# A change to a kernel

A Trainium2 kernel in raw Bass. Each change is traced through the code before it is run; then its result is given, and at the end why.

## The inputs

From the reference program:

~~~python
kernel_name = 'mk_perceiver_d1_seqx_r2_a6c956'
~~~

The reference program's inputs, by name, type and shape:

~~~text
x: float32 [8, 64, 512]
ctx_1024: float32 [8, 1601, 512]
L0_xattn_Wq: float32 [512, 512]
L0_xattn_bq: float32 [512]
L0_xattn_Wk: float32 [512, 512]
L0_xattn_bk: float32 [512]
L0_xattn_Wv: float32 [512, 512]
L0_xattn_bv: float32 [512]
L0_xattn_ln_gamma: float32 [512]
L0_xattn_ln_beta: float32 [512]
L0_attn_q_weight: float32 [512, 16, 32]
L0_attn_v_weight: float32 [512, 16, 32]
L0_attn_out_w: float32 [512, 512]
L0_attn_out_b: float32 [512]
L0_ffn_w_q: float32 [512, 512]
L0_ffn_w_k: float32 [512, 512]
L0_ffn_w_gate: float32 [512, 64]
L0_ffn_value_experts: float32 [8, 8, 512, 64]
L0_ffn_output_experts: float32 [8, 8, 64, 512]
~~~

## The kernel

This version passes the check below. Parts that the changes do not touch are left out, as marked.

~~~python
from contextlib import ExitStack
from math import sqrt
import concourse.bass as bass
from concourse import mybir
F32 = mybir.dt.float32
F32R = mybir.dt.float32r
BF16 = mybir.dt.bfloat16
ALU = mybir.AluOpType
ACT = mybir.ActivationFunctionType
AX_X = mybir.AxisListType.X
P = 128
MASKED = -1e30
LN_EPS = 1e-5
def perceiver_block(nc, a, out):
    B, S, D = a["x"].shape
    T = a["ctx_1024"].shape[1]
    N = B * S
    KC = D // P
    NT = N // P
    ROWS = 4
    CH = T // (P * ROWS)
    REM = T - CH * P * ROWS
    NSLOT = CH * ROWS + 1
    H1 = 16
    D1 = D // H1
    H2 = 8
    D2 = D // H2
    NE = 8
    NG = S // 16
    INV1 = 1.0 / sqrt(D1)
    SCALE2 = float(D2) ** -0.5
    NADD = NSLOT - 1
    SUMMED = [ROWS * c + ROWS - 1 for c in range(CH)] + [NADD]
    assert (N, D, KC, NT, CH, NG) == (512, 512, 4, 4, 3, 4) and 0 < REM < P
    with ExitStack() as ctx:
        def sb(name, shape, dt=F32):
            return ctx.enter_context(nc.sbuf_tensor(name, shape, dt))
        def sem(name):
            return ctx.enter_context(nc.semaphore(name))
# ... lines 40 to 43 left out
        xn = sb("xn", [P, NT, D])
        qT = sb("qT", [P, KC, N])
        g32 = sb("g32", [P, KC, D])
        mb = sb("mb", [P, KC, D])
        wk = sb("wk", [P, KC, D])
        kv = sb("kv", [P, B, D])
        sx = sb("sx", [P, B, D])
        wvh = sb("wvh", [P, KC, D], F32R)
        wvl = sb("wvl", [P, KC, D], F32R)
# ... lines 53 to 60 left out
        ident = sb("ident", [P, P])
# ... lines 62 to 64 left out
        sqb = sb("sqb", [P, NG, H1])
        causal = sb("causal", [P, 4 * P], BF16)
        neghalf = sb("neghalf", [P, P], F32R)
        cb = sb("cb", [P, KC, P])
        scol = sb("scol", [P, KC, B])
        ones = sb("ones", [P, 1])
        expo = sb("expo", [P, NT])
        stats = sb("stats", [P, NT, 6])
        mv = sb("mv", [P, NT, 2])
        vareps = sb("vareps", [P, NT])
        rstd = sb("rstd", [P, NT])
        negmax = sb("negmax", [P, 2, 4])
        rz = sb("rz", [P, 2, 4])
# ... lines 78 to 81 left out
        rv = psum_tmp[0:B, :]
        tmp = raw[:, 9:11, :]
        wg_raw = raw[:, 8, :].rearrange("p (k n) -> p k n", n=P)
        wg_hi = hi[:, 8, :].rearrange("p (k n) -> p k n", n=P)
        wg_lo = lo[:, 8, :].rearrange("p (k n) -> p k n", n=P)
        sxf = sx[:, :, :].rearrange("p b d -> p (b d)")
        vv = sxf[:, 0:NG * H1 * (D1 + 1)].rearrange("p (g h e) -> p g h e", g=NG, h=H1)
        vals = sxf[:, 0:NT * H2 * (D2 + 1)].rearrange("p (i h e) -> p i h e", i=NT, h=H2)
        ering = sxf[:, 2112:2112 + 2 * D].rearrange("p (r n) -> p r n", r=2)
        gateT = sxf[:, 3136:3136 + N]
        gsc = raw[:, 11, :].rearrange("p (r n) -> p r n", r=2)
        gates = gsc[:, 0, :]
        gsel = gsc[:, 1, :]
# ... lines 95 to 97 left out
        bank = [ctx.enter_context(nc.psum_tensor(f"bank{n}", [P, 512], F32)) for n in range(8)]
# ... lines 99 to 110 left out
        gram_mm, g_act, g_dve, gt_mm, gh_done, gl_done = (sem(s) for s in ("gram_mm", "g_act", "g_dve", "gt_mm", "gh_done", "gl_done"))
        m_mm, m_done, kv_mm, kv_done = (sem(s) for s in ("m_mm", "m_done", "kv_mm", "kv_done"))
        s_mm, s_done, r_mm, rk_done, rv_done, r2_mm, r2_tmp, r2_even, r2_done = (
            sem(s) for s in ("s_mm", "s_done", "r_mm", "rk_done", "rv_done", "r2_mm", "r2_tmp", "r2_even", "r2_done"))
        att_mm, y_done, xb_done, z_done, x1_done, ob_done = (
            sem(s) for s in ("att_mm", "y_done", "xb_done", "z_done", "x1_done", "ob_done"))
        qq_done, qq_hi, qq_lo, vv_mm, vv_done, vv_one = (sem(s) for s in ("qq_done", "qq_hi", "qq_lo", "vv_mm", "vv_done", "vv_one"))
        d_mm, d_exp, d_kept, sqb_mm, sqb_done, sv_mm, sv_rz, sv_done = (
            sem(s) for s in ("d_mm", "d_exp", "d_kept", "sqb_mm", "sqb_done", "sv_mm", "sv_rz", "sv_done"))
        lg_mm, mx_done, nm_done, e_done, eT_mm, eT_done, pv_mm, rz_done, pv_done = (
            sem(s) for s in ("lg_mm", "mx_done", "nm_done", "e_done", "eT_mm", "eT_done", "pv_mm", "rz_done", "pv_done"))
        pT_mm, pT_hi, pT_lo, op_mm, x2_done = (sem(s) for s in ("pT_mm", "pT_hi", "pT_lo", "op_mm", "x2_done"))
        k_done, wg_hi_done, wg_lo_done, gl_mm, gT_done, gl2_mm, ge_done, g_step, gm_done = (
# ... lines 124 to 130 left out
        def blocks(w):
            return w.rearrange("(k p) n -> p k n", p=P)
        def half(h):
            return slice(4 * h, 4 * h + 4)
        def chunk(c):
            return (slice(ROWS * c, ROWS * c + ROWS), P) if c < CH else (slice(CH * ROWS, CH * ROWS + 1), REM)
        def gram_cols(m):
            return min(m, KC - 2) * P
        def near_out(p):
            return bank[4 + p % 4][:, 0:2 * NG * (D1 + 1)]
        def three(pe, dst, wh, wl, xh, xl, first, last):
            pe.matmul(dst, wh, xh, start=first, stop=False)
            pe.matmul(dst, wh, xl, start=False, stop=False)
            return pe.matmul(dst, wl, xh, start=False, stop=last)
        @block.sync
        def _(sp):
            sp.dma_start(xres[:, :, :], a["x"].rearrange("b s d -> (b s) d").rearrange("(i p) d -> p i d", p=P)).then_inc(ld_x, 16)
            sp.dma_start(mb[:, :, :], blocks(a["WqT"])).then_inc(ld_wq, 16)
            sp.dma_start(bq[:, :], a["bq"].rearrange("(k p) -> p k", p=P), allow_slow_non_contiguous=True).then_inc(ld_bq, 16)
            def load_ctx(b, c):
                r, k = chunk(c)
                if c < CH:
                    src = a["ctx_1024"][b, c * P * ROWS:(c + 1) * P * ROWS, :].rearrange("(p r) d -> p r d", r=ROWS)
                else:
                    src = a["ctx_1024"][b, CH * P * ROWS:T, :].rearrange("p (r d) -> p r d", r=1)
                sp.dma_start(raw[0:k, r, :], src).then_inc(ld_ctx[c], 16)
            for c in (3, 0, 1, 2):
                load_ctx(0, c)
            sp.dma_start(kv[:, 0:4, :], blocks(a["qw"])).then_inc(ld_qv, 16)
            sp.dma_start(kv[:, 4:8, :], blocks(a["vw"])).then_inc(ld_qv, 16)
            sp.dma_start(wv_raw, blocks(a["WvT"])).then_inc(ld_wv, 16)
            sp.dma_start(wk[:, :, :], blocks(a["WkT"])).then_inc(ld_wk, 16)
            for t, name in ((gamma, "gamma"), (beta, "beta"), (out_b, "out_b")):
                sp.dma_start(t[:, :], a[name].rearrange("(o d) -> o d", o=1).broadcast_to([P, D])).then_inc(ld_par, 16)
            sp.dma_start(bv8[:, :], a["bv"].rearrange("(o d) -> o d", o=1).broadcast_to([B, D])).then_inc(ld_par, 16)
            with sp.Fori(1, B) as b:
                for c in range(CH + 1):
# ... lines 168 to 209 left out
        def _(pool):
            pool.memset(ident[:, :], 0.0).then_inc(consts, 1)
            pool.memset(identb[:, :], 0.0).then_inc(consts, 1)
            pool.memset(headmask[:, :], 1.0).then_inc(consts, 1)
            pool.memset(samepos[:, :], 0.0).then_inc(consts, 1)
            pool.memset(causal[:, :], 0.0).then_inc(consts, 1)
            pool.memset(ones[:, :], 1.0).then_inc(consts, 1)
            pool.memset(expo[:, :], -0.5).then_inc(consts, 1)
            pool.memset(neghalf[:, :].bitcast(F32), -0.5).then_inc(consts, 1)
            tie4 = tie[:, :].rearrange("p (g e) -> p g e", e=NE)
            for e in range(NE):
                pool.memset(tie4[:, :, e], float(NE - e)).then_inc(consts, 1)
            pool.wait_ge(consts, 8 + NE)
            for m in (ident, identb):
# ... lines 224 to 226 left out
            pool.affine_select(out=hm, in_=hm, compare_op=ALU.is_ge, fill=0.0, base=0,
                               pattern=[[-D1, 4], [0, D1]], channel_multiplier=1).then_inc(consts, 1)
            pool.wait_ge(consts, 11 + NE)
            pool.affine_select(out=hm, in_=hm, compare_op=ALU.is_ge, fill=0.0, base=D1 - 1,
                               pattern=[[D1, 4], [0, D1]], channel_multiplier=-1).then_inc(consts, 1)
            def rstd_of(n, i):
                pool.wait_ge(s_var[n], i + 1)
                pool.tensor_tensor(rstd[:, i:i + 1], vareps[:, i:i + 1], expo[:, 0:1], ALU.pow).then_inc(s_rstd[n], 1)
# ... lines 235 to 275 left out
            def mask_heads(b):
                pool.wait_ge(r2_tmp, b + 1)
                kvb = kv[:, b, :].rearrange("p (k n) -> p k n", n=P)
                pool.tensor_tensor(kvb, kvb, headmask[:, :].unsqueeze(1).broadcast_to([P, KC, P]), ALU.mult).then_inc(r2_even, 1)
            mask_heads(0)
            mask_heads(2)
# ... lines 282 to 289 left out
            rstd_of(2, 2)
            rstd_of(2, 3)
            for i in range(NT):
                pool.wait_ge(s_norm[2], i + 1)
                pool.tensor_tensor(xres[:, i, :], xres[:, i, :], out_b[:, :], ALU.add).then_inc(ob_done, 1)
            pool.wait_ge(r2_mm, B)
            pool.memset(vv[:, :, :, D1:D1 + 1], 1.0).then_inc(vv_one, 1)
            pool.wait_ge(r2_mm, B)
            pool.wait_ge(ld_rows, 48)
            pool.memset(wg_raw[:, :, H2 * NE:P], 0.0).then_inc(wg_hi_done, 1)
            for i in range(NT):
                rstd_of(3, i)
            pool.wait_ge(sv_mm, H1 // 2)
            pool.memset(vals[:, :, :, :], 0.0).then_inc(v_zero, 1)
            pool.wait_ge(v_zero, 1)
            pool.memset(vals[:, :, :, D2:D2 + 1], 1.0).then_inc(v_zero, 1)
            def add_values(e):
                for i in range(NT):
                    pool.wait_ge(v_gated, e * NT + i + 1)
                    v = vals[:, i, :, 0:D2]
                    pool.tensor_tensor(v, v, tmp[:, i % 2, :].rearrange("p (h k) -> p h k", k=D2), ALU.add).then_inc(v_added, 1)
# ... lines 311 to 313 left out
        def _(act):
            def xT_high(n):
                for k in range(KC):
                    act.wait_ge(xT_mm, KC * n + k + 1)
                    act.activation(gh[:, k, :], bank[k][:, :], ACT.Copy).then_inc(xT_hi, 1)
            act.wait_ge(ld_wq, 16)
            act.activation(wvh[:, :, :], mb[:, :, :], ACT.Copy).then_inc(w_hi, 1)
            xT_high(0)
            def ctx_high(b, c, first):
                r, k = chunk(c)
                act.wait_ge(ld_ctx[c], b * 16 + 16)
                if not first:
                    act.wait_ge(gram_mm, b * 4 + c - 3)
                act.activation(hi[0:k, r, :], raw[0:k, r, :], ACT.Copy).then_inc(ctx_hi, 1)
            def g_high(b, first):
                act.wait_ge(gram_mm, b * 4 + 4)
                if not first:
                    act.wait_ge(gl_done, b * 5)
                    act.wait_ge(gt_mm, b)
                act.activation(g32[:, 0, :], bank[0][:, :], ACT.Copy).then_inc(g_act, 1)
                act.activation(g32[:, 1, P:D], bank[1][:, P:D], ACT.Copy).then_inc(g_act, 1)
            def gh_high(b, first):
# ... lines 336 to 347 left out
            def m_copy(b):
                for m in range(KC):
                    act.wait_ge(m_mm, b * 4 + m + 1)
                    act.activation(mb[:, m, :], bank[5 + m % 2][:, :], ACT.Copy).then_inc(m_done, 1)
# ... lines 352 to 372 left out
            act.wait_ge(s_mm, 1)
            act.activation(scol[:, :, :], bank[0][:, 0:KC * B].rearrange("p (k b) -> p k b", b=B), ACT.Copy).then_inc(s_done, 1)
            m_copy(B - 1)
            act.wait_ge(r_mm, 1)
            act.activation(rk, bank[1][0:B, :], ACT.Copy).then_inc(rk_done, 1)
            def w_high(n, slot, count):
                act.wait_ge(ld_w[slot], 16 * count)
                act.activation(hi[:, half(slot), :], raw[:, half(slot), :], ACT.Copy).then_inc(w_hi, 1)
            w_high(W_Q1, 0, 1)
            w_high(W_OUT, 1, 1)
            xT_high(1)
            def regroup(t):
                return t.rearrange("p (g t q) -> p t g q", t=P // 16, q=16)
            for k in range(KC):
                act.wait_ge(q_mm, KC + k + 1)
                act.activation(regroup(qT[:, k, :]), bank[4 + k][:, :].rearrange("p (t g q) -> p t g q", g=NG, q=16),
                               ACT.Copy).then_inc(q_done, 1)
                act.activation(regroup(xn[:, k, :]), bank[4 + k][:, :].rearrange("p (t g q) -> p t g q", g=NG, q=16),
                               ACT.Square).then_inc(qq_done, 1)
                act.wait_ge(qq_done, k + 1)
                act.activation(wvh[:, k, :], xn[:, k, :], ACT.Copy).then_inc(qq_hi, 1)
            act.wait_ge(sqb_mm, 1)
            act.activation(sqb[:, :, :], bank[4][:, 0:NG * H1].rearrange("p (g h) -> p g h", h=H1), ACT.Copy,
                           scale=-INV1).then_inc(sqb_done, 1)
            act.wait_ge(sqb_done, 1)
            def nearness(h):
                act.wait_ge(d_mm, h // 2 + 1)
                if h >= 8:
                    act.wait_ge(sv_mm, h // 2 - 3)
                for g in range(NG):
                    cols = slice(g * P, (g + 1) * P)
                    act.activation(kv[:, h % 8, cols], bank[h % 4][:, cols], ACT.Exp,
                                   bias=sqb[:, g, h:h + 1], scale=2.0 * INV1).then_inc(d_exp, 1)
            for h in range(H1):
                nearness(h)
            def exps(u):
                act.wait_ge(nm_done, u + 1)
                if u >= 2:
                    act.wait_ge(eT_mm, u - 1)
                for s in range(4):
                    act.activation(ering[:, u % 2, s * P:(s + 1) * P], bank[u % 2][:, s * P:(s + 1) * P], ACT.Exp,
                                   bias=negmax[:, u % 2, s:s + 1], scale=1.0).then_inc(e_done, 1)
            w_high(W_Q2, 0, 2)
            for k in range(KC):
                act.wait_ge(pT_mm, k + 1)
                act.activation(wvh[:, k, :].rearrange("p (t g q) -> p g t q", g=NG, q=16),
                               bank[k][:, :].rearrange("p (g t q) -> p g t q", g=NG, q=16), ACT.Copy).then_inc(pT_hi, 1)
            act.wait_ge(op_mm, NT)
            w_high(W_K2, 1, 2)
            act.wait_ge(ld_wg, 16)
            act.wait_ge(wg_hi_done, 1)
            act.activation(wg_hi, wg_raw, ACT.Copy).then_inc(wg_hi_done, 1)
            xT_high(2)
            for k in range(KC):
                act.wait_ge(q_mm, 2 * KC + k + 1)
                act.activation(qT[:, k, :], bank[4 + k][:, :], ACT.Copy, scale=SCALE2).then_inc(q_done, 1)
            w_high(W_VE, 0, 3)
            act.wait_ge(gl_mm, 1)
            act.activation(gateT[0:H2 * NE, :], bank[4][0:H2 * NE, :], ACT.Copy).then_inc(gT_done, 1)
            act.wait_ge(gl2_mm, 1)
            act.activation(gates, bank[5][:, 0:NT * H2 * NE], ACT.Exp, scale=-1.0).then_inc(ge_done, 1)
            for u in range(8):
                exps(u)
            w_high(W_VE + 1, 1, 3)
            def expert_high(slot, count, used):
                act.wait_ge(ld_w[slot], count)
                act.wait_ge(used[0], used[1])
                act.activation(hi[:, half(slot), :], raw[:, half(slot), :], ACT.Copy).then_inc(w_hi, 1)
            with act.Fori(1, NE // 2) as j:
                for s in range(2):
# ... lines 443 to 445 left out
            def oT_high(e, buf):
                for k in range(KC):
                    act.wait_ge(oT_mm, e * 4 + k + 1)
                    act.activation(buf[:, k, :], bank[4 + k][:, :], ACT.Copy).then_inc(oT_hi, 1)
            oT_high(0, wvh)
            oT_high(1, gh)
# ... lines 452 to 459 left out
        def _(pe):
            def value_query_products():
                pe.wait_ge(ld_qv, 32)
                pe.wait_ge(q_done, KC)
                for c in range(KC):
                    for k in range(KC):
                        cols = slice(c * P, (c + 1) * P)
                        mm = pe.matmul(bank[7][:, cols], kv[:, k, cols], kv[:, 4 + k, cols], start=(k == 0), stop=(k == KC - 1))
                mm.then_inc(c_mm, 1)
            def transposes(n):
                for i in range(NT):
                    pe.wait_ge(s_norm[(0, 2, 3)[n]], i + 1)
                    for k in range(KC):
                        mm = pe.transpose(bank[k][:, i * P:(i + 1) * P], xn[:, i, k * P:(k + 1) * P], ident[:, :])
                        if i == NT - 1:
                            mm.then_inc(xT_mm, 1)
            def project(wh, wl, banks, n):
                for c in range(KC):
                    for k in range(KC):
                        if c == 0:
                            pe.wait_ge(xT_lo, KC * n + k + 1)
                        cols = slice(c * P, (c + 1) * P)
                        mm = three(pe, bank[banks + c][:, :], wh[:, k, cols], wl[:, k, cols],
                                   gh[:, k, :], gl[:, k, :], k == 0, k == KC - 1)
                    mm.then_inc(q_mm, 1)
# ... lines 485 to 507 left out
            def g_transposes(b, first):
                pe.wait_ge(g_act, b * 2 + 2)
                pe.wait_ge(g_dve, b + 1)
                if first:
                    pe.wait_ge(q_done, KC)
                else:
                    pe.wait_ge(gl_done, b * 5)
                for n in range(1, KC):
                    pe.transpose(bank[3][:, (n - 1) * P:n * P], g32[:, 0, n * P:(n + 1) * P], ident[:, :])
                for n in range(2, KC):
                    mm = pe.transpose(bank[4][:, (n - 2) * P:(n - 1) * P], g32[:, 1, n * P:(n + 1) * P], ident[:, :])
                mm.then_inc(gt_mm, 1)
# ... lines 520 to 559 left out
            def sum_rows(n, w):
                for k in range(KC):
                    mm = pe.matmul(bank[n][0:B, :], scol[:, k, :], w[:, k, :], start=(k == 0), stop=(k == KC - 1))
                mm.then_inc(r_mm, 1)
            def v_rows():
                pe.wait_ge(g_dve, B)
                pe.wait_ge(ld_wv2, 16)
                sum_rows(2, g32)
            sum_rows(1, wk)
            kv_of(B - 1, False, v_rows)
            def rank2(b):
                if b == 0:
                    pe.wait_ge(ld_rows, 48)
                    pe.wait_ge(ld_bvrow, 16)
                if b >= 2:
                    pe.wait_ge(r2_tmp, b - 1)
                for c in range(KC):
                    cols = slice(c * P, (c + 1) * P)
                    mm = pe.matmul(bank[3 + b % 2][:, cols], a2[:, b, cols], b2[:, b, cols], start=True, stop=True)
                mm.then_inc(r2_mm, 1)
            def attend(i):
                if i == 2:
                    pe.wait_ge(kv_done, B)
                pe.wait_ge(r2_even, i + 1)
                pe.wait_ge(r2_done, i + 1)
                for b in (2 * i, 2 * i + 1):
                    for c in range(KC):
                        cols = slice(c * P, (c + 1) * P)
                        p0 = S * (b % 2)
                        mm = pe.matmul(bank[(5, 6, 7, 4)[i]][p0:p0 + S, cols], qT[:, c, b * S:(b + 1) * S], kv[:, b, cols],
                                       start=True, stop=True)
                mm.then_inc(att_mm, 1)
# ... lines 592 to 599 left out
            for g in range(NG):
                for c in range(KC):
                    pe.wait_ge(q_done, KC + c + 1)
                    mm = pe.matmul(bank[g][:, c * P:(c + 1) * P], qT[:, c, g * P:(g + 1) * P], cb[:, c, :], start=True, stop=True)
                mm.then_inc(vv_mm, 1)
            for c in range(KC):
                pe.wait_ge(qq_done, c + 1)
                for g in range(NG):
                    mm = pe.matmul(bank[4][:, g * H1 + 4 * c:g * H1 + 4 * c + 4], xn[:, c, g * P:(g + 1) * P],
                                   headmask[:, :].rearrange("p (h d) -> p h d", d=D1)[:, :, 0], start=True, stop=True)
            mm.then_inc(sqb_mm, 1)
            def distances(p):
                heads = (2 * p, 2 * p + 1)
                c = p // 2
                if p == 0:
                    pe.wait_ge(vv_done, NG)
                if p % 2 == 0:
                    pe.wait_ge(qq_lo, c + 1)
                if p >= 2:
                    pe.wait_ge(d_exp, 8 * (p - 1))
                for h in heads:
                    j = slice(D1 * (h % 4), D1 * (h % 4) + D1)
                    pe.matmul(bank[h % 4][:, :], neghalf[j, :], wvh[j, c, :], start=True, stop=False)
                for h in heads:
                    j = slice(D1 * (h % 4), D1 * (h % 4) + D1)
                    pe.matmul(bank[h % 4][:, :], neghalf[j, :], wvl[j, c, :], start=False, stop=False)
                for g in range(NG):
                    cols = slice(g * P, (g + 1) * P)
                    for h in heads:
                        q = qT[D1 * (h % 4):D1 * (h % 4) + D1, c, cols]
                        mm = pe.matmul(bank[h % 4][:, cols], q, q, start=False, stop=(g == NG - 1))
                mm.then_inc(d_mm, 1)
            def near_values(p):
                if p == 0:
                    pe.wait_ge(vv_one, 1)
                    pe.wait_ge(sqb_done, 1)
                if p >= 4:
                    pe.wait_ge(sv_done, p - 3)
                o = near_out(p).rearrange("p (n e) -> p n e", e=D1 + 1)
                for h in (2 * p, 2 * p + 1):
                    pe.wait_ge(d_kept, h + 1)
                    for g in range(NG):
                        mm = pe.matmul(o[:, (h % 2) * NG + g, :], kv[:, h % 8, g * P:(g + 1) * P], vv[:, g, h, :],
                                       start=True, stop=True)
                mm.then_inc(sv_mm, 1)
            distances(0)
            for p in range(1, H1 // 2):
                distances(p)
                near_values(p - 1)
            near_values(H1 // 2 - 1)
            def transpose_e(u):
                pe.wait_ge(e_done, 4 * (u + 1))
                if u >= 2:
                    pe.wait_ge(eT_done, u - 1)
                for s in range(4):
                    mm = pe.transpose(bank[2 + u % 2][:, s * P:(s + 1) * P], ering[:, u % 2, s * P:(s + 1) * P], ident[:, :])
                mm.then_inc(eT_mm, 1)
            def weigh(u, eT, values, d):
                pe.wait_ge(eT_done, 8)
                if u >= 4:
                    pe.wait_ge(pv_done, u - 3)
                for s in range(4):
                    mm = pe.matmul(bank[4 + u % 4][:, s * (d + 1):(s + 1) * (d + 1)], eT[:, s * P:(s + 1) * P], values(s),
                                   start=True, stop=True)
                mm.then_inc(pv_mm, 1)
            pe.wait_ge(sv_done, H1 // 2)
            for k in range(KC):
                for g in range(NG):
                    mm = pe.transpose(bank[k][:, g * P:(g + 1) * P], mb[:, g, k * P:(k + 1) * P], ident[:, :])
                mm.then_inc(pT_mm, 1)
            for i in range(NT):
                for k in range(KC):
                    if i == 0:
                        pe.wait_ge(pT_lo, k + 1)
                        pe.wait_ge(w_lo, 4)
                    rows = slice(i * P, (i + 1) * P)
                    mm = three(pe, bank[4 + i][:, :], wvh[:, k, rows], wvl[:, k, rows], hi[:, 4 + k, :], lo[:, 4 + k, :],
                               k == 0, k == KC - 1)
                mm.then_inc(op_mm, 1)
            pe.wait_ge(pT_lo, KC)
            transposes(2)
            pe.wait_ge(w_lo, 5)
# ... lines 682 to 713 left out
            def value_products(e, slot, first):
                pe.wait_ge(w_lo, e + 7)
                for i in range(NT):
                    if first:
                        pe.wait_ge(ge_done, 1)
                    else:
                        pe.wait_ge(v_gated, e * NT + i - 3)
                    for k in range(KC):
                        rows = slice(i * P, (i + 1) * P)
                        mm = three(pe, bank[4 + i][:, :], gh[:, k, rows], gl[:, k, rows], hi[:, 4 * slot + k, :],
                                   lo[:, 4 * slot + k, :], k == 0, k == KC - 1)
                    mm.then_inc(v_mm, 1)
# ... lines 726 to 737 left out
            def gated_T(e):
                pe.wait_ge(og_done, e * NT + NT)
                for k in range(KC):
                    if not isinstance(e, int) or e:
                        pe.wait_ge(oT_lo, e * 4 + k - 3)
                    for i in range(NT):
                        mm = pe.transpose(bank[4 + k][:, i * P:(i + 1) * P], xn[:, i, k * P:(k + 1) * P], ident[:, :])
                    mm.then_inc(oT_mm, 1)
# ... lines 746 to 770 left out
        def _(dve):
            def norm_front(n, i):
                src = xn if n == 1 else xres
                dve.bn_stats(stats[:, i, :], src[:, i, :]).then_inc(s_stats[n], 1)
                dve.wait_ge(s_stats[n], i + 1)
                dve.bn_aggr(mv[:, i, :], stats[:, i, :]).then_inc(s_aggr[n], 1)
                dve.wait_ge(s_aggr[n], i + 1)
                dve.tensor_scalar(vareps[:, i:i + 1], mv[:, i, 1:2], LN_EPS, None, ALU.add).then_inc(s_var[n], 1)
            def norm_back(n, i):
                src = xn if n == 1 else xres
                dve.wait_ge(s_rstd[n], i + 1)
                dve.tensor_scalar(xn[:, i, :], src[:, i, :], mv[:, i, 0:1], rstd[:, i:i + 1],
                                  ALU.subtract, ALU.mult).then_inc(s_norm[n], 1)
            def xT_low(n):
                for k in range(KC):
                    dve.wait_ge(xT_hi, KC * n + k + 1)
                    dve.tensor_tensor(gl[:, k, :], bank[k][:, :], gh[:, k, :].bitcast(F32), ALU.subtract).then_inc(xT_lo, 1)
# ... lines 788 to 796 left out
            def query_copy(k):
                dve.wait_ge(q_mm, k + 1)
                dve.tensor_scalar(qT[:, k, :], bank[4 + k][:, :], bq[:, k:k + 1], INV1, ALU.add, ALU.mult).then_inc(q_done, 1)
            def ctx_low(b, c):
                r, k = chunk(c)
                dve.wait_ge(ctx_hi, b * 4 + c + 1)
                dve.tensor_tensor(lo[0:k, r, :], raw[0:k, r, :], hi[0:k, r, :].bitcast(F32), ALU.subtract).then_inc(ctx_lo, 1)
            def g_copy(b, first):
                dve.wait_ge(gram_mm, b * 4 + 4)
                if not first:
                    dve.wait_ge(gh_done, b * 5)
                    dve.wait_ge(gt_mm, b)
                dve.tensor_copy(g32[:, 2:4, 2 * P:D], bank[2][:, :].rearrange("p (m n) -> p m n", m=2)).then_inc(g_dve, 1)
            def gl_low(b):
                def sub(o, i0, i1):
                    dve.tensor_tensor(o, i0, i1.bitcast(F32), ALU.subtract).then_inc(gl_done, 1)
                dve.wait_ge(gh_done, b * 5 + 3)
                dve.wait_ge(g_dve, b + 1)
                sub(gl[:, 0, :], g32[:, 0, :], gh[:, 0, :])
                sub(gl[:, 1, P:D], g32[:, 1, P:D], gh[:, 1, P:D])
                sub(gl[:, 2:4, 2 * P:D], g32[:, 2:4, 2 * P:D], gh[:, 2:4, 2 * P:D])
                dve.wait_ge(gh_done, b * 5 + 5)
                sub(gl[:, 1:4, 0:P], bank[3][:, 0:3 * P].rearrange("p (m n) -> p m n", n=P), gh[:, 1:4, 0:P])
                sub(gl[:, 2:4, P:2 * P], bank[4][:, 0:2 * P].rearrange("p (m n) -> p m n", n=P), gh[:, 2:4, P:2 * P])
            def kv_copy(b):
                dve.wait_ge(kv_mm, b + 1)
                dve.tensor_copy(kv[:, b, :], bank[7][:, :]).then_inc(kv_done, 1)
            def sum_copy(b):
                dve.wait_ge(ctx_sum, b * NADD + NADD)
                dve.tensor_scalar(sx[:, b, :], psum_tmp[:, :], 1.0, None, ALU.mult).then_inc(sum_out, 1)
# ... lines 827 to 857 left out
            def w_low(n, slot):
                dve.wait_ge(w_hi, n + 3)
                dve.tensor_tensor(lo[:, half(slot), :], raw[:, half(slot), :], hi[:, half(slot), :].bitcast(F32),
                                  ALU.subtract).then_inc(w_lo, 1)
            w_low(W_Q1, 0)
            kv_copy(B - 1)
            def rank2_add(b):
                dve.wait_ge(r2_mm, b + 1)
                dve.wait_ge(kv_done, b + 1)
                dve.tensor_tensor(kv[:, b, :], kv[:, b, :], bank[3 + b % 2][:, :], ALU.add).then_inc(r2_tmp, 1)
                if b % 2:
                    dve.wait_ge(r2_tmp, b + 1)
                    kvb = kv[:, b, :].rearrange("p (k n) -> p k n", n=P)
                    dve.tensor_tensor(kvb, kvb, headmask[:, :].unsqueeze(1).broadcast_to([P, KC, P]), ALU.mult).then_inc(r2_done, 1)
            def part1_out(i):
                dve.wait_ge(s_norm[0], i + 1)
                dve.wait_ge(att_mm, i + 1)
                dve.tensor_tensor(xn[:, i, :], xn[:, i, :], bank[(5, 6, 7, 4)[i]][:, :], ALU.add).then_inc(y_done, 1)
                dve.wait_ge(y_done, i + 1)
                norm_front(1, i)
            def part1_residual(i):
                norm_back(1, i)
                dve.wait_ge(s_norm[1], i + 1)
                dve.tensor_tensor(mb[:, i, :], xn[:, i, :], gamma[:, :], ALU.mult).then_inc(z_done, 1)
                dve.wait_ge(z_done, i + 1)
                dve.wait_ge(xb_done, i + 1)
                dve.tensor_tensor(xres[:, i, :], xres[:, i, :], mb[:, i, :], ALU.add).then_inc(x1_done, 1)
                dve.wait_ge(x1_done, i + 1)
                norm_front(2, i)
# ... lines 887 to 904 left out
            xT_low(1)
            for k in range(KC):
                dve.wait_ge(qq_hi, k + 1)
                dve.tensor_tensor(wvl[:, k, :], xn[:, k, :], wvh[:, k, :].bitcast(F32), ALU.subtract).then_inc(qq_lo, 1)
            for g in range(NG):
                dve.wait_ge(vv_mm, g + 1)
                dve.tensor_copy(vv[:, g, :, 0:D1], bank[g][:, :].rearrange("p (h e) -> p h e", e=D1)).then_inc(vv_done, 1)
            w_low(W_OUT, 1)
            def keep_near(h):
                dve.wait_ge(d_exp, 4 * (h + 1))
                dve.wait_ge(bfconst, 2 * (P // 16) - 1)
                e = kv[:, h % 8, :].rearrange("p (g n) -> p g n", n=P)
                dve.scalar_tensor_tensor(out=e, in0=e, scalar=1.0, in1=samepos[:, :].unsqueeze(1).broadcast_to([P, NG, P]),
                                         op0=ALU.min, op1=ALU.mult).then_inc(d_kept, 1)
            def near_norm(p):
                dve.wait_ge(sv_mm, p + 1)
                o = near_out(p).rearrange("p (hh g e) -> p hh g e", hh=2, e=D1 + 1)
                sums = stats[:, 0:2, 0:4]
                dve.reciprocal(sums, o[:, :, :, D1]).then_inc(sv_rz, 1)
                dve.wait_ge(sv_rz, p + 1)
                dve.tensor_tensor(mb[:, :, 2 * p * D1:2 * (p + 1) * D1].rearrange("p g (hh e) -> p hh g e", hh=2),
                                  o[:, :, :, 0:D1], sums.unsqueeze(3).broadcast_to([P, 2, NG, D1]), ALU.mult).then_inc(sv_done, 1)
                dve.wait_ge(sv_done, p + 1)
            keep_near(0)
            keep_near(1)
            for p in range(1, H1 // 2):
                keep_near(2 * p)
                keep_near(2 * p + 1)
                near_norm(p - 1)
            near_norm(H1 // 2 - 1)
            def unit_max(u):
                dve.wait_ge(lg_mm, u + 1)
                if u >= 2:
                    dve.wait_ge(e_done, 4 * (u - 1))
                blocks4 = bank[u % 2][:, :].rearrange("p (s n) -> p s n", n=P)
                dve.tensor_reduce(rz[:, u % 2, :], blocks4, AX_X, ALU.max).then_inc(mx_done, 1)
                dve.wait_ge(mx_done, u + 1)
                dve.tensor_scalar(negmax[:, u % 2, :], rz[:, u % 2, :], -1.0, None, ALU.mult).then_inc(nm_done, 1)
            def unit_eT(u, dst):
                dve.wait_ge(eT_mm, u + 1)
                dve.tensor_copy(dst, bank[2 + u % 2][:, :]).then_inc(eT_done, 1)
            def unit_out(u, dst, d):
                dve.wait_ge(pv_mm, u + 1)
                o = bank[4 + u % 4][:, 0:4 * (d + 1)].rearrange("p (s e) -> p s e", e=d + 1)
                rzu = stats[:, :, u % 2]
                if u >= 2:
                    dve.wait_ge(pv_done, u - 1)
                dve.reciprocal(rzu, o[:, :, d]).then_inc(rz_done, 1)
                dve.wait_ge(rz_done, u + 1)
                dve.tensor_tensor(dst, o[:, :, 0:d], rzu.unsqueeze(2).broadcast_to([P, 4, d]), ALU.mult).then_inc(pv_done, 1)
            w_low(W_Q2, 0)
            for k in range(KC):
                dve.wait_ge(pT_hi, k + 1)
                dve.tensor_tensor(wvl[:, k, :].rearrange("p (t g q) -> p g t q", g=NG, q=16),
                                  bank[k][:, :].rearrange("p (g t q) -> p g t q", g=NG, q=16),
                                  wvh[:, k, :].bitcast(F32).rearrange("p (t g q) -> p g t q", g=NG, q=16),
                                  ALU.subtract).then_inc(pT_lo, 1)
            for i in range(NT):
                dve.wait_ge(op_mm, i + 1)
                dve.wait_ge(ob_done, i + 1)
                dve.tensor_tensor(xres[:, i, :], xres[:, i, :], bank[4 + i][:, :], ALU.add).then_inc(x2_done, 1)
                dve.wait_ge(x2_done, i + 1)
                norm_front(3, i)
# ... lines 968 to 972 left out
            dve.wait_ge(wg_hi_done, 2)
            dve.tensor_tensor(wg_lo, wg_raw, wg_hi.bitcast(F32), ALU.subtract).then_inc(wg_lo_done, 1)
            w_low(W_VE, 0)
            for k in range(KC):
                dve.wait_ge(q_mm, 3 * KC + k + 1)
                dve.tensor_copy(mb[:, k, :], bank[k][:, :]).then_inc(k_done, 1)
            step = [0]
            def link(ins):
                step[0] += 1
                ins.then_inc(g_step, 1)
                dve.wait_ge(g_step, step[0])
            def by_head(t):
                return t.rearrange("p (g e) -> p g e", e=NE)
# ... lines 986 to 1007 left out
            def gated(e, first):
                g3 = gm.rearrange("p (i h e) -> p i h e", i=NT, h=H2)
                for i in range(NT):
                    dve.wait_ge(v_mm, e * NT + i + 1)
                    if not (first and i < 2):
                        dve.wait_ge(v_added, e * NT + i - 1)
                    g = g3[:, i, :, bass.ds(e, 1)] if not isinstance(e, int) else g3[:, i, :, e:e + 1]
                    dve.tensor_tensor(tmp[:, i % 2, :].rearrange("p (h k) -> p h k", k=D2),
                                      bank[4 + i][:, :].rearrange("p (h k) -> p h k", k=D2),
                                      g.broadcast_to([P, H2, D2]), ALU.mult).then_inc(v_gated, 1)
            def expert_lo(slot, count):
                dve.wait_ge(w_hi, count)
                dve.tensor_tensor(lo[:, half(slot), :], raw[:, half(slot), :], hi[:, half(slot), :].bitcast(F32),
                                  ALU.subtract).then_inc(w_lo, 1)
# ... lines 1022 to 1031 left out
            def oT_low(e, bufh, bufl):
                for k in range(KC):
                    dve.wait_ge(oT_hi, e * 4 + k + 1)
                    dve.tensor_tensor(bufl[:, k, :], bank[4 + k][:, :], bufh[:, k, :].bitcast(F32), ALU.subtract).then_inc(oT_lo, 1)
            def gate_tile(e, i):
                g3 = gm.rearrange("p (i h e) -> p i h e", i=NT, h=H2)
                g = g3[:, i, :, bass.ds(e, 1)] if not isinstance(e, int) else g3[:, i, :, e:e + 1]
                dve.tensor_tensor(xn[:, i, :].rearrange("p (h k) -> p h k", k=D2),
                                  mb[:, i, :].rearrange("p (h k) -> p h k", k=D2),
                                  g.broadcast_to([P, H2, D2]), ALU.mult).then_inc(og_done, 1)
            def gate_out(e):
                dve.wait_ge(oT_mm, e * 4)
                for i in range(NT):
                    gate_tile(e, i)
# ... lines 1046 to 1064 left out
def kernel(x, ctx_1024, L0_xattn_Wq, L0_xattn_bq, L0_xattn_Wk, L0_xattn_bk, L0_xattn_Wv, L0_xattn_bv,
# ... lines 1066 to 1070 left out
    D = x.shape[-1]
    E = L0_ffn_value_experts.shape[0]
# ... lines 1073 to 1085 left out
    for name, v in host.items():
        v = np.ascontiguousarray(v)
        arrays[f"in_{name}"] = v
        drams[name] = nc.dram_tensor(f"in_{name}", v.shape, mybir.dt.from_np(v.dtype), kind="ExternalInput").ap()
    out = nc.dram_tensor("out", x.shape, F32, kind="ExternalOutput").ap()
# ... lines 1091 to 1094 left out
~~~

## The check

Each version is built for the chip and then run in the instruction-level simulator with its race detector on. The run must end, and the outputs must be finite and agree with the reference within bounds. A version can fail by a data race, a semaphore race, a deadlock, NaN or inf, wrong values, a read of memory that it has not written, or a refusal by the build. The simulator fills memory that was never written with NaN and refuses most reads of bytes that still belong to an earlier tile.

## Change 1, to the kernel above

~~~diff
--- before.py
+++ after.py
@@ -68,6 +68,7 @@
         cb = sb("cb", [P, KC, P])
         scol = sb("scol", [P, KC, B])
         ones = sb("ones", [P, 1])
+        ones32 = sb("ones32", [P, D1])
         expo = sb("expo", [P, NT])
         stats = sb("stats", [P, NT, 6])
         mv = sb("mv", [P, NT, 2])
@@ -85,7 +86,7 @@
         wg_hi = hi[:, 8, :].rearrange("p (k n) -> p k n", n=P)
         wg_lo = lo[:, 8, :].rearrange("p (k n) -> p k n", n=P)
         sxf = sx[:, :, :].rearrange("p b d -> p (b d)")
-        vv = sxf[:, 0:NG * H1 * (D1 + 1)].rearrange("p (g h e) -> p g h e", g=NG, h=H1)
+        vv = sxf[:, 0:NG * D].rearrange("p (g n) -> p g n", g=NG)
         vals = sxf[:, 0:NT * H2 * (D2 + 1)].rearrange("p (i h e) -> p i h e", i=NT, h=H2)
         ering = sxf[:, 2112:2112 + 2 * D].rearrange("p (r n) -> p r n", r=2)
         gateT = sxf[:, 3136:3136 + N]
@@ -114,7 +115,7 @@
             sem(s) for s in ("s_mm", "s_done", "r_mm", "rk_done", "rv_done", "r2_mm", "r2_tmp", "r2_even", "r2_done"))
         att_mm, y_done, xb_done, z_done, x1_done, ob_done = (
             sem(s) for s in ("att_mm", "y_done", "xb_done", "z_done", "x1_done", "ob_done"))
-        qq_done, qq_hi, qq_lo, vv_mm, vv_done, vv_one = (sem(s) for s in ("qq_done", "qq_hi", "qq_lo", "vv_mm", "vv_done", "vv_one"))
+        qq_done, qq_hi, qq_lo, vv_mm, vv_done, ones_done = (sem(s) for s in ("qq_done", "qq_hi", "qq_lo", "vv_mm", "vv_done", "ones_done"))
         d_mm, d_exp, d_kept, sqb_mm, sqb_done, sv_mm, sv_rz, sv_done = (
             sem(s) for s in ("d_mm", "d_exp", "d_kept", "sqb_mm", "sqb_done", "sv_mm", "sv_rz", "sv_done"))
         lg_mm, mx_done, nm_done, e_done, eT_mm, eT_done, pv_mm, rz_done, pv_done = (
@@ -136,8 +137,9 @@
             return (slice(ROWS * c, ROWS * c + ROWS), P) if c < CH else (slice(CH * ROWS, CH * ROWS + 1), REM)
         def gram_cols(m):
             return min(m, KC - 2) * P
-        def near_out(p):
-            return bank[4 + p % 4][:, 0:2 * NG * (D1 + 1)]
+        num, den = bank[6], bank[7]
+        def trio(r):
+            return range(3 * r, min(3 * r + 3, H1))
         def three(pe, dst, wh, wl, xh, xl, first, last):
             pe.matmul(dst, wh, xh, start=first, stop=False)
             pe.matmul(dst, wh, xl, start=False, stop=False)
@@ -214,6 +216,7 @@
             pool.memset(samepos[:, :], 0.0).then_inc(consts, 1)
             pool.memset(causal[:, :], 0.0).then_inc(consts, 1)
             pool.memset(ones[:, :], 1.0).then_inc(consts, 1)
+            pool.memset(ones32[:, :], 1.0).then_inc(ones_done, 1)
             pool.memset(expo[:, :], -0.5).then_inc(consts, 1)
             pool.memset(neghalf[:, :].bitcast(F32), -0.5).then_inc(consts, 1)
             tie4 = tie[:, :].rearrange("p (g e) -> p g e", e=NE)
@@ -293,13 +296,11 @@
                 pool.wait_ge(s_norm[2], i + 1)
                 pool.tensor_tensor(xres[:, i, :], xres[:, i, :], out_b[:, :], ALU.add).then_inc(ob_done, 1)
             pool.wait_ge(r2_mm, B)
-            pool.memset(vv[:, :, :, D1:D1 + 1], 1.0).then_inc(vv_one, 1)
-            pool.wait_ge(r2_mm, B)
             pool.wait_ge(ld_rows, 48)
             pool.memset(wg_raw[:, :, H2 * NE:P], 0.0).then_inc(wg_hi_done, 1)
             for i in range(NT):
                 rstd_of(3, i)
-            pool.wait_ge(sv_mm, H1 // 2)
+            pool.wait_ge(sv_mm, KC)
             pool.memset(vals[:, :, :, :], 0.0).then_inc(v_zero, 1)
             pool.wait_ge(v_zero, 1)
             pool.memset(vals[:, :, :, D2:D2 + 1], 1.0).then_inc(v_zero, 1)
@@ -396,15 +397,22 @@
                            scale=-INV1).then_inc(sqb_done, 1)
             act.wait_ge(sqb_done, 1)
             def nearness(h):
-                act.wait_ge(d_mm, h // 2 + 1)
+                act.wait_ge(d_mm, h // 3 + 1)
                 if h >= 8:
-                    act.wait_ge(sv_mm, h // 2 - 3)
+                    act.wait_ge(sv_mm, h // 4 - 1)
                 for g in range(NG):
                     cols = slice(g * P, (g + 1) * P)
-                    act.activation(kv[:, h % 8, cols], bank[h % 4][:, cols], ACT.Exp,
+                    act.activation(kv[:, h % 8, cols], bank[h % 6][:, cols], ACT.Exp,
                                    bias=sqb[:, g, h:h + 1], scale=2.0 * INV1).then_inc(d_exp, 1)
+            def near_high(c):
+                act.wait_ge(sv_done, c + 1)
+                act.activation(wvh[:, c, :], mb[:, c, :], ACT.Copy).then_inc(pT_hi, 1)
             for h in range(H1):
                 nearness(h)
+                if h % 4 == 3 and h >= 11:
+                    near_high((h - 11) // 4)
+            near_high(KC - 2)
+            near_high(KC - 1)
             def exps(u):
                 act.wait_ge(nm_done, u + 1)
                 if u >= 2:
@@ -413,10 +421,6 @@
                     act.activation(ering[:, u % 2, s * P:(s + 1) * P], bank[u % 2][:, s * P:(s + 1) * P], ACT.Exp,
                                    bias=negmax[:, u % 2, s:s + 1], scale=1.0).then_inc(e_done, 1)
             w_high(W_Q2, 0, 2)
-            for k in range(KC):
-                act.wait_ge(pT_mm, k + 1)
-                act.activation(wvh[:, k, :].rearrange("p (t g q) -> p g t q", g=NG, q=16),
-                               bank[k][:, :].rearrange("p (g t q) -> p g t q", g=NG, q=16), ACT.Copy).then_inc(pT_hi, 1)
             act.wait_ge(op_mm, NT)
             w_high(W_K2, 1, 2)
             act.wait_ge(ld_wg, 16)
@@ -608,45 +612,42 @@
                     mm = pe.matmul(bank[4][:, g * H1 + 4 * c:g * H1 + 4 * c + 4], xn[:, c, g * P:(g + 1) * P],
                                    headmask[:, :].rearrange("p (h d) -> p h d", d=D1)[:, :, 0], start=True, stop=True)
             mm.then_inc(sqb_mm, 1)
-            def distances(p):
-                heads = (2 * p, 2 * p + 1)
-                c = p // 2
-                if p == 0:
+            def distances(r):
+                if r == 0:
                     pe.wait_ge(vv_done, NG)
-                if p % 2 == 0:
-                    pe.wait_ge(qq_lo, c + 1)
-                if p >= 2:
-                    pe.wait_ge(d_exp, 8 * (p - 1))
-                for h in heads:
-                    j = slice(D1 * (h % 4), D1 * (h % 4) + D1)
-                    pe.matmul(bank[h % 4][:, :], neghalf[j, :], wvh[j, c, :], start=True, stop=False)
-                for h in heads:
-                    j = slice(D1 * (h % 4), D1 * (h % 4) + D1)
-                    pe.matmul(bank[h % 4][:, :], neghalf[j, :], wvl[j, c, :], start=False, stop=False)
+                pe.wait_ge(qq_lo, min(3 * r + 2, H1 - 1) // 4 + 1)
+                if r >= 2:
+                    pe.wait_ge(d_exp, 4 * (3 * r - 3))
+                place = [(bank[h % 6], slice(D1 * (h % 4), D1 * (h % 4) + D1), h // 4) for h in trio(r)]
+                for b, row, c in place:
+                    pe.matmul(b[:, :], neghalf[row, :], wvh[row, c, :], start=True, stop=False)
+                for b, row, c in place:
+                    pe.matmul(b[:, :], neghalf[row, :], wvl[row, c, :], start=False, stop=False)
                 for g in range(NG):
-                    cols = slice(g * P, (g + 1) * P)
-                    for h in heads:
-                        q = qT[D1 * (h % 4):D1 * (h % 4) + D1, c, cols]
-                        mm = pe.matmul(bank[h % 4][:, cols], q, q, start=False, stop=(g == NG - 1))
+                    tok = slice(g * P, (g + 1) * P)
+                    for b, row, c in place:
+                        mm = pe.matmul(b[:, tok], qT[row, c, tok], qT[row, c, tok], start=False, stop=(g == NG - 1))
                 mm.then_inc(d_mm, 1)
-            def near_values(p):
-                if p == 0:
-                    pe.wait_ge(vv_one, 1)
-                    pe.wait_ge(sqb_done, 1)
-                if p >= 4:
-                    pe.wait_ge(sv_done, p - 3)
-                o = near_out(p).rearrange("p (n e) -> p n e", e=D1 + 1)
-                for h in (2 * p, 2 * p + 1):
-                    pe.wait_ge(d_kept, h + 1)
-                    for g in range(NG):
-                        mm = pe.matmul(o[:, (h % 2) * NG + g, :], kv[:, h % 8, g * P:(g + 1) * P], vv[:, g, h, :],
-                                       start=True, stop=True)
+            def near_values(c):
+                if c == 0:
+                    pe.wait_ge(ones_done, 1)
+                else:
+                    pe.wait_ge(sv_done, c)
+                pe.wait_ge(d_kept, 4 * c + 4)
+                for g in range(NG):
+                    tok = slice(g * P, (g + 1) * P)
+                    for j in range(4):
+                        h = 4 * c + j
+                        pe.matmul(num[D1 * j:D1 * j + D1, tok], vv[:, g, h * D1:(h + 1) * D1], kv[:, h % 8, tok], start=True, stop=True)
+                    for j in range(4):
+                        h = 4 * c + j
+                        mm = pe.matmul(den[D1 * j:D1 * j + D1, tok], ones32[:, :], kv[:, h % 8, tok], start=True, stop=True)
                 mm.then_inc(sv_mm, 1)
             distances(0)
-            for p in range(1, H1 // 2):
-                distances(p)
-                near_values(p - 1)
-            near_values(H1 // 2 - 1)
+            distances(1)
+            for r in range(2, 6):
+                distances(r)
+                near_values(r - 2)
             def transpose_e(u):
                 pe.wait_ge(e_done, 4 * (u + 1))
                 if u >= 2:
@@ -662,11 +663,7 @@
                     mm = pe.matmul(bank[4 + u % 4][:, s * (d + 1):(s + 1) * (d + 1)], eT[:, s * P:(s + 1) * P], values(s),
                                    start=True, stop=True)
                 mm.then_inc(pv_mm, 1)
-            pe.wait_ge(sv_done, H1 // 2)
-            for k in range(KC):
-                for g in range(NG):
-                    mm = pe.transpose(bank[k][:, g * P:(g + 1) * P], mb[:, g, k * P:(k + 1) * P], ident[:, :])
-                mm.then_inc(pT_mm, 1)
+            pe.wait_ge(sv_done, KC)
             for i in range(NT):
                 for k in range(KC):
                     if i == 0:
@@ -908,7 +905,7 @@
                 dve.tensor_tensor(wvl[:, k, :], xn[:, k, :], wvh[:, k, :].bitcast(F32), ALU.subtract).then_inc(qq_lo, 1)
             for g in range(NG):
                 dve.wait_ge(vv_mm, g + 1)
-                dve.tensor_copy(vv[:, g, :, 0:D1], bank[g][:, :].rearrange("p (h e) -> p h e", e=D1)).then_inc(vv_done, 1)
+                dve.tensor_copy(vv[:, g, :], bank[g][:, :]).then_inc(vv_done, 1)
             w_low(W_OUT, 1)
             def keep_near(h):
                 dve.wait_ge(d_exp, 4 * (h + 1))
@@ -916,22 +913,24 @@
                 e = kv[:, h % 8, :].rearrange("p (g n) -> p g n", n=P)
                 dve.scalar_tensor_tensor(out=e, in0=e, scalar=1.0, in1=samepos[:, :].unsqueeze(1).broadcast_to([P, NG, P]),
                                          op0=ALU.min, op1=ALU.mult).then_inc(d_kept, 1)
-            def near_norm(p):
-                dve.wait_ge(sv_mm, p + 1)
-                o = near_out(p).rearrange("p (hh g e) -> p hh g e", hh=2, e=D1 + 1)
-                sums = stats[:, 0:2, 0:4]
-                dve.reciprocal(sums, o[:, :, :, D1]).then_inc(sv_rz, 1)
-                dve.wait_ge(sv_rz, p + 1)
-                dve.tensor_tensor(mb[:, :, 2 * p * D1:2 * (p + 1) * D1].rearrange("p g (hh e) -> p hh g e", hh=2),
-                                  o[:, :, :, 0:D1], sums.unsqueeze(3).broadcast_to([P, 2, NG, D1]), ALU.mult).then_inc(sv_done, 1)
-                dve.wait_ge(sv_done, p + 1)
-            keep_near(0)
-            keep_near(1)
-            for p in range(1, H1 // 2):
-                keep_near(2 * p)
-                keep_near(2 * p + 1)
-                near_norm(p - 1)
-            near_norm(H1 // 2 - 1)
+            def near_norm(c):
+                dve.wait_ge(sv_mm, c + 1)
+                dve.reciprocal(xn[:, c, :], den[:, :]).then_inc(sv_rz, 1)
+                dve.wait_ge(sv_rz, c + 1)
+                dve.tensor_tensor(mb[:, c, :].rearrange("p (t g q) -> p g t q", g=NG, q=16),
+                                  num[:, :].rearrange("p (g t q) -> p g t q", g=NG, q=16),
+                                  xn[:, c, :].rearrange("p (g t q) -> p g t q", g=NG, q=16), ALU.mult).then_inc(sv_done, 1)
+            def near_low(c):
+                dve.wait_ge(pT_hi, c + 1)
+                dve.tensor_tensor(wvl[:, c, :], mb[:, c, :], wvh[:, c, :].bitcast(F32), ALU.subtract).then_inc(pT_lo, 1)
+            for h in range(H1):
+                keep_near(h)
+                if h % 4 == 1 and h >= 9:
+                    near_norm((h - 9) // 4)
+            near_norm(KC - 2)
+            near_norm(KC - 1)
+            for c in range(KC):
+                near_low(c)
             def unit_max(u):
                 dve.wait_ge(lg_mm, u + 1)
                 if u >= 2:
@@ -953,12 +952,6 @@
                 dve.wait_ge(rz_done, u + 1)
                 dve.tensor_tensor(dst, o[:, :, 0:d], rzu.unsqueeze(2).broadcast_to([P, 4, d]), ALU.mult).then_inc(pv_done, 1)
             w_low(W_Q2, 0)
-            for k in range(KC):
-                dve.wait_ge(pT_hi, k + 1)
-                dve.tensor_tensor(wvl[:, k, :].rearrange("p (t g q) -> p g t q", g=NG, q=16),
-                                  bank[k][:, :].rearrange("p (g t q) -> p g t q", g=NG, q=16),
-                                  wvh[:, k, :].bitcast(F32).rearrange("p (t g q) -> p g t q", g=NG, q=16),
-                                  ALU.subtract).then_inc(pT_lo, 1)
             for i in range(NT):
                 dve.wait_ge(op_mm, i + 1)
                 dve.wait_ge(ob_done, i + 1)
~~~

### Trace

1. Hunks in order.
 - `ones32` [P, 32] F32 added, 128 bytes per partition.
 - `vv` becomes [P, 4, 512] over `sxf` 0..2047.
 - Semaphore `vv_one` becomes `ones_done`.
 - `near_out` goes; `num, den = bank[6], bank[7]` and `trio(r)` arrive.
 - Pool: memset of `ones32`; the `vv` ones memset goes; the `vals` memset waits `sv_mm >= KC`.
 - ACT: `nearness` reads `bank[h % 6]` with new counts; `near_high` writes `wvh`; the old `pT_mm` loop goes.
 - PE: `distances(r)` in trios on banks 0..5; `near_values(c)` writes banks 6 and 7; the `mb` transposes go.
 - DVE: `vv` copy is flat; `near_norm` uses `xn` and `mb[:, c, :]`; `near_low` writes `wvl`; the old low loop goes.

2. Operand legality. `num[D1*j:D1*j+D1, tok]` starts at partitions 0, 32, 64, 96, with stationary `vv[:, g, h*32:(h+1)*32]` [128, 32] and moving `kv[:, h % 8, tok]` [128, 128]. The output is [32, 128]. `ones32` is [128, 32], likewise. Each matmul is its own group with `start=True` and `stop=True`, so the bit clearing within a bank and quadrant harms no open sum; finished data stays. `near_norm` multiplies `num` (PSUM) by `xn` (SBUF), so it has one PSUM tensor input. These close.

3. Bytes of `sxf`. `vv` ends at 2048, below `ering` at 2112. All of `vv` is written by `tensor_copy(vv[:, g, :], bank[g][:, :])`, g = 0..3, before `distances(0)` passes `vv_done >= 4`. `ones32` is written by Pool, and `near_values(0)` waits `ones_done >= 1`. No unwritten read. The `vals` memset waits `sv_mm >= 4`, after the last read of `vv`. This closes.

4. Can the counts deadlock? First trips: `distances(0)` makes heads 0,1,2 and `distances(1)` heads 3,4,5. `distances(2)` waits `d_exp >= 12`, heads 0..2, and gives heads 6,7,8. `near_values(0)` waits `d_kept >= 4`; heads 0..3 need only `d_mm >= 2`. `distances(3)` waits `d_exp >= 24`, heads 0..5. ACT head 8 waits `sv_mm >= 1` and `d_mm >= 3`; both come.
 Middle trip: `near_values(1)` waits `sv_done >= 1` from `near_norm(0)`, which follows `keep_near(9)`. Head 9 needs `d_mm >= 4`, already issued by `distances(3)`. `near_values(2)` waits `sv_done >= 2`, after `keep_near(13)`; head 13 needs `d_mm >= 5` from `distances(4)` and `sv_mm >= 2`. `near_high(0)` sits after head 11 and needs only `sv_done >= 1`.
 Last trip: `distances(5)` has head 15 in bank 3 and waits `d_exp >= 48`. `near_norm(2)` follows `keep_near(15)`, then `near_values(3)` passes `sv_done >= 3`. `near_high(1..3)` and `near_low(0..3)` follow. No cycle.

5. Ring of eight `kv` slots. Head 8 overwrites slot 0 after `sv_mm >= 1`, which covers heads 0..3. Head 11 (slot 3) is the same; head 12 (slot 4) waits `sv_mm >= 2`. Closed.

6. Does `near_high(c)` overwrite `wvh[:, c, :]` while distances read it? At c = 0 it waits `sv_done >= 1`, behind `near_values(0)`, which PE issues after `distances(2)`; chunk 0 is last read in `distances(1)`. At c = 1, `near_values(1)` follows `distances(3)` and chunk 1 ends in `distances(2)`. At c = 2, heads 8..11 end in `distances(3)`. At c = 3, `near_values(3)` follows `distances(5)`. The Trainium skill's TensorE page says matmuls complete in program order, so the increment covers the earlier reads. `wvl` follows `pT_hi`. Closed.

7. `xn[:, c, :]` as scratch for the reciprocal: PE reads `xn` in the sqb matmuls, before `sv_mm`. ACT's read into `wvh` ends by `qq_hi`, which DVE waited for. The multiply waits `sv_rz >= c + 1`. Closed.

8. Reuse of banks 0..5 for distances. Trio 2 on banks 0,1,2 waits for exps of heads 0..2; trio 3 on banks 3,4,5 waits for heads 3..5; trio 4 waits `d_exp >= 36`, heads 0..8; trio 5 waits 48, covering head 9 in bank 3. What about the first use of each bank? Banks 0..3 held the value products, and `vv_done >= 4` closes them. Bank 5 held the q projection: ACT's two reads of it end by `qq_done >= 2`, which PE awaited before sqb.

9. Bank 4's first use. PE writes the square sums there: `pe.matmul(bank[4][:, g * H1 + 4 * c:...` then `mm.then_inc(sqb_mm, 1)`. ACT reads them: `act.wait_ge(sqb_mm, 1)`, `act.activation(sqb[:, :, :], bank[4][:, 0:NG * H1]...)`, then `sqb_done`. The new `distances(1)` covers heads 3,4,5, and head 4 gives `bank[4 % 6]`, that is bank 4, written over all 512 columns with `start=True`.
 What holds that write behind ACT's read? `distances(0)` waits `vv_done >= 4` and `qq_lo >= 1`; `distances(1)` waits `qq_lo >= min(5, 15) // 4 + 1 = 2`; the `d_exp` wait begins only at r = 2.
 Could `vv_done` or `qq_lo` imply the read? `qq_lo` follows `qq_hi`, which ACT increments before reaching the sqb copy. `vv_done` is DVE's, after `vv_mm` and those same `qq_hi` values. Neither follows `sqb_done`.
 The old code had only bank h % 4 for distances, and `pe.wait_ge(sqb_done, 1)` stood in `near_values(0)` ahead of its bank 4 output. The diff deletes that line, and the remaining `act.wait_ge(sqb_done, 1)` orders ACT only. PE's code from the sqb matmuls to `distances(1)` is printed whole, so no hidden wait lies there. The write and the read are unordered. The skill's PSUM page adds that two engines on one bank and quadrant at once raise an error and return wrong data to readers.

10. Remaining: layout. `num` has head rows and query columns; the distance matrix before the masks is symmetric under the bias, and the `(t g q)` write into `mb` matches the removed permuted copy. The output projection reads `wvh`/`wvl` after `pT_lo`, and writes banks 4..7 after `sv_done >= KC`. No value fault appears.

11. Weighing: the only fault found is bank 4 between ACT's copy into `sqb` and PE's head 4 distances. It is missing on every schedule as an ordering, even if `distances(0)` usually gives ACT enough time for the values to come out right. A race detector should report it first.

Verdict before the run: it fails with a data race (chance of passing: 7 in 100).

### Result

The version failed with a data race.

~~~text
PsumBankConflict: PSUM bank conflict (core 0): PE WRITE(bank4) and the earlier Activation READ(bank4) both use PSUM bank 4, partitions 0-31, and nothing orders them: the earlier instruction is Activation instruction #147 and engine PE is only synchronized with Activation instructions through #146.
Prior Instruction I-682 : ACT Activation wait:S[sqb_mm]>=1 out=[dt.float32@sqb_set:[[64, 128], [1, 64]]] in=[dt.float32@bank4_set:[[512, 128], [1, 64]], 0, -0.17677669529663687, 0] func=ActivationFunctionType.Copy  update:S[sqb_done]++1
Current Instruction I-2100 :  PE Matmult out=[dt.float32@bank4_set:[[512, 128], [1, 512]]] in=[dt.float32r@wvh_set+512:[[2048, 32], [1, 512]], dt.float32r@neghalf_set:[[128, 32], [1, 128]]] start_tensor_calc=True stop_tensor_calc=False tile_size=(32, 128) tile_position=(0, 0) 
~~~

## Trying a fix

Step 9 found it: I-682 is ACT's copy of `bank[4]` into `sqb`, #147, which raises `sqb_done`; I-2100 is head 4's first matmul in `distances(1)`. PE is ordered only through #146. PE must await `sqb_done` before trio 1, the first to touch bank 4.

~~~diff
--- before.py
+++ after.py
@@ -616,4 +616,6 @@
                 if r == 0:
                     pe.wait_ge(vv_done, NG)
+                if r == 1:
+                    pe.wait_ge(sqb_done, 1)
                 pe.wait_ge(qq_lo, min(3 * r + 2, H1 - 1) // 4 + 1)
                 if r >= 2:
~~~

The wait puts head 4's write after ACT's read of bank 4. It cannot deadlock: ACT's copy needs only `sqb_mm`, which PE raises before `distances(0)`. Later writes to bank 4 follow in PE order and have their own `d_exp` waits. Banks 6 and 7 follow `qq_done >= 4`. The remaining risk is a second fault behind the first, in the new scratch, the layout or a left-out line; none shows in the printed code. Chance of passing: 88 in 100.

The patched version passed the check.

The run confirms the wait in the simulator; the patched version was not run on a chip. It cures the fault and keeps the whole change. It gives up the overlap of ACT's `sqb` copy with heads 3 and 5, which use banks 3 and 5; a wait just before head 4's first matmul would free only head 3's first matmul, since the rest of the trio follows it in PE order. "Later writes to bank 4" do not all have `d_exp` waits: head 10 does, while the output projection waits `sv_done >= KC`.

## Why change 1 failed

Two engines that use one PSUM bank and quadrant must be ordered, which the check enforces and the Trainium skill's PSUM page states. That page says an overlap on a chip raises an error and spoils reads; whether `distances(0)` delays PE enough to avoid it there is not run.

Before the change, distances stayed in banks 0 to 3, and `pe.wait_ge(sqb_done, 1)` in `near_values(0)` preceded the first reuse of bank 4.

The trace in hindsight. The trace's verdict was right, and step 9 decided it. Step 8 leaves out the first use of banks 6 and 7; PE's `qq_done` waits up to 4 close it. The patched version adds one wait and passes, so for the simulator it settles the doubts on deadlock, the `kv` ring, the scratch in `xn` and the layout. No second fault showed.

To carry over. When a change spreads work over more PSUM banks, list the last accesses by other engines to each newly used bank and find waits, direct or through another engine, that put them before the first new write, especially if the diff also deletes such a wait.
